# A change to a kernel

A Trainium2 kernel in raw Bass for eight cores. Each change is traced through the code before it is run; then its result is given, and at the end why.

## The inputs

From the reference program:

~~~python
kernel_name = 'mk_vit_tower_cls_d2_tok_img512_r4_559c61'
~~~

The reference program's inputs, by name, type and shape, before any split over the cores:

~~~text
x: float32 [8, 32, 32, 29]
cls_tok: float32 [1, 1, 128]
L0_tok_W: float32 [29, 128]
L0_attn_Wq: float32 [128, 512]
L0_attn_Wk: float32 [128, 512]
L0_attn_Wv: float32 [128, 1024]
L0_attn_Wo: float32 [1024, 128]
L0_attn_bo: float32 [128]
L0_attn_gamma: float32 [128]
L0_attn_beta: float32 [128]
L0_ffn_W_q: float32 [128, 1024]
L0_ffn_keys: float32 [8, 64, 2, 64]
L0_ffn_down_embed: float32 [16384, 128]
L0_ffn_up_embed: float32 [16384, 128]
L1_attn_kernel: float32 [3, 128, 128]
L1_ffn_r_w1: float32 [128, 32]
L1_ffn_r_b1: float32 [32]
L1_ffn_r_w2: float32 [32, 3]
L1_ffn_r_b2: float32 [3]
L1_ffn_wq0: float32 [128, 128]
L1_ffn_wk0: float32 [128, 128]
L1_ffn_wv0: float32 [128, 128]
L1_ffn_wo0: float32 [128, 128]
L1_ffn_wq1: float32 [128, 128]
L1_ffn_wk1: float32 [128, 64]
L1_ffn_wv1: float32 [128, 64]
L1_ffn_wo1: float32 [128, 128]
L1_ffn_wq2: float32 [128, 128]
L1_ffn_wk2: float32 [128, 16]
L1_ffn_wv2: float32 [128, 16]
L1_ffn_wo2: float32 [128, 128]
~~~

## The kernel

This version passes the check below. Parts that the changes do not touch are left out, as marked.

~~~python
import math
from contextlib import ExitStack
import numpy as np
import concourse.bass as bass
from concourse import mybir
FP32 = mybir.dt.float32
I32 = mybir.dt.int32
FR = mybir.dt.float32r
ALU = mybir.AluOpType
ACT = mybir.ActivationFunctionType
AX = mybir.AxisListType.X
CORES = 8
IMAGES = 2
SEQ = 1025
F = 29
D = 128
H0, K0 = 8, 64
NE_HEADS, NKEYS, DKEY, TOPK = 8, 64, 64, 16
H1, K1 = 8, 16
KV_OPTS = (8, 4, 1)
RH = D // 4
T = 114
NT = 9
SP = T * NT
CH = 342
NC = SP // CH
LAST = SEQ - (NT - 1) * T
BANK = 512
RUN = [TOPK // (i + 1) for i in range(TOPK)]
START = [sum(RUN[:i]) for i in range(TOPK)]
NCAND = sum(RUN)
SINGLES = next(i for i in range(TOPK) if RUN[i] == 1)
REMOVED = -3.0e38
UNITS = H0 * NT
CHUNKS = H0 * NC
STREAM = IMAGES * UNITS
ALL_CHUNKS = IMAGES * CHUNKS
RANK0 = 2048
LN_EPS = 1e-5
POST_EPS = 1e-6
MASKED = -1.0e9
TOKENS_SLOT = UNITS - NT
LOOK_SLOT = UNITS + 18
LAST_SLOTS = 12
STATS_SLOT = 11
RSTD_SLOT = STATS_SLOT + NT
NORM_SLOT = 50
SETUP_SLOTS = (37, 38, 40, 41, 46, 47)
HIDDEN_STEP = 3
PAIR_SLOTS = (1, 2, 4)
MOVES = 6
WHOLE_HEADS = range(H0, IMAGES * H0)
SIM_SLOTS = (0, 3, 5)
LOOK_PERIOD = 18
LOOK_STEPS = ((1, 1, 2, 4, 4, 5, 7, 8, 8, 9, 12, 17),
              (6, 6, 7, 10, 10, 11, 14, 16, 17, 18, 21, 25),
              (13, 13, 14, 15, 15, 16, 20, 21, 21, 23, 27, 29))
POOL_STEPS = ((5, 6, 10, 14), (11, 12, 19, 22), (16, 17, 25, 27))
EXP_SLOTS = (7, 13, 18)
def sim_slot(n):
    return LOOK_SLOT + NT * (n // 3) + SIM_SLOTS[n % 3]
def tile_start(t):
    return LOOK_SLOT + LOOK_PERIOD * (t // 3)
def look_steps(slot):
    return [(t, step) for step in range(12) for t in range(NT) if tile_start(t) + LOOK_STEPS[t % 3][step] == slot]
def pool_steps(slot):
    return [(t, step) for step in (3, 2, 0, 1) for t in range(NT) if tile_start(t) + POOL_STEPS[t % 3][step] == slot]
def look_exps(slot):
    return [t for t in range(NT) if tile_start(t) + EXP_SLOTS[t % 3] == slot]
def lookahead_jobs():
    jobs = [(-1, 0, "p", 0, c) for c in range(NC)] + [(-1, 0, "m", 0, c) for c in range(4)]
    for s in range(STREAM + LAST_SLOTS):
        head, r = s // NT, s % NT
        second = 1 if s < UNITS else 2
        if s >= 9 and (s - 9) % 3 == 0 and (s - 9) // 3 < ALL_CHUNKS:
            jobs.append((s, 0, "o", (s - 9) // 3 // NC, (s - 9) // 3))
        if head + 1 < IMAGES * H0:
            if r in PAIR_SLOTS:
                jobs.append((s, 0, "p", head + 1, PAIR_SLOTS.index(r)))
            if r in (6, 7, 8):
                jobs.append((s, second, "v", head + 1, r - 6))
        if s < NC:
            jobs.append((s, second, "v", 0, s))
        if s in SETUP_SLOTS:
            jobs.append((s, 2, "w", 0, SETUP_SLOTS.index(s)))
        if s == TOKENS_SLOT:
            jobs += [(s, second, "t", 0, c) for c in range(NC)]
        if 0 <= s - (LOOK_SLOT - 4) < NC:
            jobs.append((s, second, "x", 0, s - (LOOK_SLOT - 4)))
        if s == LOOK_SLOT - 1:
            jobs.append((s, second, "d", 0, 0))
        jobs += [(s, second, "s", 0, n) for n in range(2 * NT) if sim_slot(n) == s]
    return jobs
JOBS = lookahead_jobs()
FIRST_JOBS = sum(job[0] < 0 for job in JOBS)
def ring_items():
    def maxima(stage):
        p, c = stage // NC, stage % NC
        units = [(g * NT + t) * 2 + j for g in (2 * p, 2 * p + 1) for t in range(3 * c, 3 * c + 3) for j in range(2)]
        return [("max", n, part) for n in units for part in range(NC)]
    items = [(-1,) + item for item in maxima(0)]
    for stage in range(STAGES2):
        after = maxima(stage + 1) if stage + 1 < STAGES2 else []
        slot = NT * stage - 1
        items += [(slot,) + item for item in after[:AHEAD]]
        items += [(slot, "shift", g, stage % NC) for g in (2 * (stage // NC), 2 * (stage // NC) + 1)]
        later = after[AHEAD:]
        items += [(NT * stage + k * NT // len(later),) + item for k, item in enumerate(later)]
    items += [(min(NT * (n + 1) + 2, QUADS + 1), "sum", n, 0) for n in range(STAGES2)]
    items += [(min(NT * (n + 1) + 3, QUADS + 1), "norm", n, 0) for n in range(STAGES2)]
    items += [(min(NT * (NC + c + 1) + 4, QUADS + 1), "out", c, 0) for c in range(NC)]
    return sorted(items, key=lambda item: item[0])
AHEAD = 4
STAGES2 = 2 * NC
PASS1 = 4 * NT * 2
QUADS = 2 * NC * NT
RING = ring_items()
BUILDS = [(kind, g, c) for g in range(4) for kind in "qk" for c in range(NC)]
BUILD_BANKS = 5
def through_ring(*item):
    return 1 + next(r for r in range(len(RING)) if RING[r][1:] == item)
def items_at(slot):
    return [r for r, item in enumerate(RING) if item[0] == slot]
def jobs_at(slot, place):
    return [i for i, job in enumerate(JOBS) if job[:2] == (slot, place)]
def splits_before(i):
    return sum(is_split(job) for job in JOBS[:i])
def is_split(job):
    return job[2] == "p" or (job[2] == "v" and job[3] not in WHOLE_HEADS)
def projections_before(i):
    return sum(job[2] in "pv" for job in JOBS[:i])
def split_units(n):
    return sum(u // NT not in WHOLE_HEADS for u in range(n))
def splits_through(kind, head):
    return splits_before(last_job(kind, head)) + 1
def last_job(kind, head):
    return max(i for i, job in enumerate(JOBS) if job[2:4] == (kind, head))
def job_bank(i):
    return i if i < FIRST_JOBS else 7
def vit_kernel(nc, x, cls_tok, W, Wq, Wk, Wv, Wo, bo, gamma, beta, W_q, keys, down, up, qkv,
               r_w1, r_b1, r_w2, r_b2, wq, wk, wv, wo, pe, out):
    ctx = ExitStack()
    with ctx:
        def sb(name, shape, dt=FP32):
            return ctx.enter_context(nc.sbuf_tensor(name, shape, dt))
        def signal(name):
            return ctx.enter_context(nc.semaphore(name))
        ps = ctx.enter_context(nc.psum_tensor("ps", [128, 8 * BANK], FP32))
        def banks(first, n, p, w):
            return ps[0:p, first * BANK:(first + n) * BANK].rearrange("p (n w) -> p n w", n=n)[:, :, 0:w]
        ident = sb("ident", [128, 128])
        sum_row = sb("sum_row", [128, 128])
        marks = sb("marks", [128, 3, 2, K1])
        mark = sb("mark", [128, 3])
        q_sign = sb("q_sign", [128, 1])
        k_sign = sb("k_sign", [128, 1])
        ones1 = sb("ones1", [1, 128])
        rank_i = sb("rank_i", [T, NT], I32)
        rank = sb("rank", [T, NT])
        base_ = sb("base", [128, NT, D])
        base = base_[0:T, :, :]
        w_tok = sb("w_tok", [F, D])
        w_kq0 = sb("w_kq0", [D, H0, 2 * K0])
        w_vo = sb("w_vo", [D, H0, D])
        w_o0 = sb("w_o0", [D, H0, D])
        bo_t = sb("bo_t", [T, D])
        gamma_t = sb("gamma_t", [T, D])
        beta_t = sb("beta_t", [T, D])
        w_sim = sb("w_sim", [D, 2 * NE_HEADS * NKEYS])
        w_down = sb("w_down", [D, NCAND])
        w_up = sb("w_up", [NCAND, D])
        w_a1 = sb("w_a1", [D, 3, D])
        rw1 = sb("rw1", [D, RH])
        rb1 = sb("rb1", [RH, 1])
        rw2 = sb("rw2", [RH, 3])
        rb2 = sb("rb2", [1, 3])
        routes = sb("routes", [128, 3 * 3 * D + 3 * 2 * D])
        w_all = routes[:, 0:9 * D].rearrange("p (i n) -> p i n", i=3)
        wo_all = routes[:, 9 * D:15 * D].rearrange("p (i g n) -> p i g n", i=3, g=2)
        look_q = routes[:, 0:NE_HEADS * 2 * DKEY]
        look_keysT = routes[:, NE_HEADS * 2 * DKEY:NE_HEADS * (2 * DKEY + NKEYS)]
        prob_first = routes[0:T, 0:4 * NE_HEADS * NCAND].rearrange("p (r h c) -> p r h c", r=4, h=NE_HEADS)
        chosen = sb("chosen", [128, 3 * D + 2 * H1 * 4 * K1])
        w_sel = chosen[:, 0:3 * D]
        w_thrice = chosen[:, 3 * D:].rearrange("p (n h r c) -> p n h r c", n=2, h=H1, r=4)
        xnT_look = chosen[:, 0:SP]
        look_qT = chosen[:, 0:NE_HEADS * 2 * DKEY]
        wo_sel = sb("wo_sel", [128, 2, D])
        xin = sb("xin", [T, NT, F])
        h = sb("h", [T, NT, D])
        h_new = sb("h_new", [T, NT, D])
        xn = sb("xn", [T, NT, D])
        xnT = sb("xnT", [D, SP])
        y = sb("y", [T, NT, D])
        stats = sb("stats", [T, NT, 6])
        mv = sb("mv", [T, NT, 2])
        rst = sb("rst", [T, 4, NT])
        mv_h = sb("mv_h", [T, NT, 2])
        rst_h = sb("rst_h", [T, 1, NT])
        mv_y = sb("mv_y", [T, NT, 2])
        rst_y = sb("rst_y", [T, 1, NT])
        rings = sb("rings", [T, 6, SP])
        ring = rings[:, 0:3, :]
        mring = rings[:, 3:6, :]
        xinT = ring[0:F, 0, :]
        small = sb("small", [128, 64])
        token_sums = sb("token_sums", [128, 2, 3])
        rowmax = sb("rowmax", [T, UNITS])
        rowsum = sb("rowsum", [T, UNITS])
        rrec = sb("rrec", [T, UNITS])
        stage = sb("stage", [128, 2048])
        oT = sb("oT", [D, 2, CH])
        WIDE = 17424
        arena_words = WIDE + 2 * NT * CH + 4 + 560
        arena = nc.lookup_mloc(sb("arena", [128, arena_words])).addr
        def place(name, word, shape, dt=FP32):
            word = (word + 7) // 8 * 8
            words = (math.prod(shape[1:]) + 7) // 8 * 8
            assert word + words <= arena_words
            return nc.alloc_sbuf_tensor_at(name, shape, dt, offset=arena + 4 * word), word + words
        big, o = place("big", 0, [128, WIDE])
        q_high, o = place("q_high", 0, [128, 2, SP], FR)
        q_rest, o = place("q_rest", o, [128, 2, SP], FR)
        k_both, o = place("k_both", o, [128, 2, SP], FR)
        kq_rest, o = place("kq_rest", o, [128, SP], FR)
        kq_high = nc.alloc_sbuf_tensor_at("kq_high", [128, SP], FR, offset=nc.lookup_mloc(base_).addr)
        w_vT = chosen[:, 0:H0 * D].rearrange("p (h n) -> p h n", h=H0)
        at_v = o
        v_high, o = place("v_high", o, [T, 2, NT, D], FR)
        v_whole, _ = place("v_whole", at_v, [T, 2, NT, D])
        value_sb, _ = place("value_sb", o, [T, 2, 3, D])
        v_rest, o = place("v_rest", o, [T, 2, NT, D], FR)
        at_pt = o
        pt_high, o = place("pt_high", o, [T, 2, NT * CH], FR)
        pt_whole, _ = place("pt_whole", at_pt, [T, 2, NT * CH])
        pt_rest, o = place("pt_rest", o, [T, 2, NT * CH], FR)
        q1T = big[:, 0:SP]
        k1T = big[:, SP:2 * SP]
        w_qT = chosen[:, 0:D]
        v1 = big[0:T, 2 * SP:2 * SP + NT * D].rearrange("p (t n) -> p t n", t=NT)
        o = 2 * SP + NT * D
        pt1 = big[0:T, o:o + 2 * SP].rearrange("p (r k q) -> p r k q", r=2, k=NT)
        o = 0
        v2 = big[0:T, o:o + NT * 256].rearrange("p (t h c) -> p t h c", t=NT, h=H1)
        o += NT * 256
        o2T = big[:, o:o + 2 * SP].rearrange("p (g s) -> p g s", g=2)
        o += 2 * SP
        p2 = big[0:T, o:o + 8 * CH].rearrange("p (r j q) -> p r j q", r=4, j=2)
        o = max(o + 8 * CH, 2 * SP + NT * D + 4 * SP)
        q_even, o = place("q_even", o, [T, 4, SP], FR)
        q_odd = nc.alloc_sbuf_tensor_at("q_odd", [T, 4, SP], FR, offset=nc.lookup_mloc(rings).addr)
        q_head = (q_even, q_odd)
        head_rows = (slice(0, 64), slice(64, T))
        k4, o = place("k4", o, [128, 4, SP], FR)
        free_later = o
        qk_high, o = place("qk_high", o, [128, 2, SP], FR)
        mpad, o = place("mpad", o, [T, 4, NT, 128])
        prob_second, o = place("prob_second", free_later, [T, 4, NE_HEADS, NCAND])
        top = sb("top", [T, 2, 2, NE_HEADS, TOPK])
        sims = sb("sims", [T, 2, NE_HEADS * NKEYS])
        cand = stage[0:T, 0:2 * NE_HEADS * NCAND].rearrange("p (r h c) -> p r h c", r=2, h=NE_HEADS)
        left = stage[0:T, 2 * NE_HEADS * NCAND:4 * NE_HEADS * NCAND].rearrange("p (r h c) -> p r h c", r=2, h=NE_HEADS)
        best = sb("best", [T, 2, NE_HEADS, TOPK])
        look_sum = sb("look_sum", [T, 2, NE_HEADS])
# ... lines 265 to 268 left out
        def prob_of(n):
            return (prob_first if n < NT else prob_second)[:, n % 4, :, :]
# ... lines 271 to 286 left out
        STAGES = ("first", "lookup", "second", "argmin", "last")
# ... lines 288 to 376 left out
        NLOAD = [0]
        NLATE = [0]
        LOOKS = 2 * NT
# ... lines 380 to 385 left out
            def load_image(b):
                xb = xs[b, :, :]
                sp.dma_start(xin[1:T, 0, :], xb[0:T - 1, :]).then_inc(x_loaded, 16)
                sp.dma_start(xin[:, 1:NT - 1, :], xb[T - 1:T * (NT - 1) - 1, :]
                             .rearrange("(t p) f -> p t f", p=T)).then_inc(x_loaded, 16)
                sp.dma_start(xin[0:LAST, NT - 1, :], xb[T * (NT - 1) - 1:SEQ - 1, :]).then_inc(x_loaded, 16)
# ... lines 392 to 395 left out
            def load(dst, src):
                NLOAD[0] += 16
                sp.dma_start(dst, src).then_inc(loaded, 16)
# ... lines 399 to 402 left out
            def load_late(dst, src):
                NLATE[0] += 16
                sp.dma_start(dst, src).then_inc(late_loaded, 16)
# ... lines 406 to 422 left out
            def move_parts(head):
                low, high = slice(0, K0), slice(K0, 2 * K0)
                sp.wait_ge(rest_done, splits_before(last_job("p", head)) + 1)
                if head >= 2:
                    sp.wait_ge(score_ps, NT * (head - 1))
                for dst, rows, src, from_rows in ((k_both, low, kq_high, low), (k_both, high, kq_rest, low),
                                                  (q_high, low, kq_high, high), (q_high, high, kq_high, high),
                                                  (q_rest, low, kq_rest, high), (q_rest, high, kq_rest, high)):
                    sp.dma_start(dst[rows, head % 2, :].bitcast(FP32),
                                 src[from_rows, :].bitcast(FP32)).then_inc(moved, 16)
            for head in range(IMAGES * H0):
                move_parts(head)
            def load_routes():
                sp.wait_ge(routes_free, 1)
                for i, nkv in enumerate(KV_OPTS):
                    sp.dma_start(w_all[:, i, 0:D], wq[i]).then_inc(routes_loaded, 16)
                    for hh in range(H1):
                        kv = hh * nkv // H1
                        for first, w in ((D, wk), (2 * D, wv)):
                            sp.dma_start(w_all[:, i, first + K1 * hh:first + K1 * (hh + 1)],
                                         w[i][:, kv * K1:(kv + 1) * K1]).then_inc(routes_loaded, 16)
                        sp.dma_start(wo_all[32 * (hh % 4):32 * (hh % 4) + K1, i, hh // 4, :],
                                     wo[i][hh * K1:(hh + 1) * K1, :]).then_inc(routes_loaded, 16)
            def finish():
                for c in range(NC):
                    first, end = 3 * c, min(3 * c + 3, NT - 1)
                    sp.wait_ge(ring_read, through_ring("out", c, 0))
                    sp.dma_start(out[T * first:T * end, :].rearrange("(t p) d -> p t d", p=T),
                                 y[:, first:end, :]).then_inc(stored, 16)
                sp.dma_start(out[T * (NT - 1):SEQ, :], y[0:LAST, NT - 1, :]).then_inc(stored, 16)
# ... lines 453 to 455 left out
        ROUTE_LOADS = 16 * len(KV_OPTS) * (1 + 3 * H1)
        @block.gpsimd
        def _(pool):
# ... lines 459 to 478 left out
            def link(ins):
                done[0] += 1
                ins.then_inc(pool_seq, 1)
                pool.wait_ge(pool_seq, done[0])
# ... lines 483 to 501 left out
            def weigh(n):
                pool.wait_ge(marked, n + 1)
                pool.wait_ge(cexp_done, n + 1)
                marks_, w = left[:, n % 2, :, :], prob_of(n)
                link(nc.gpsimd.tensor_scalar(marks_, marks_, REMOVED, None, ALU.is_equal))
                nc.gpsimd.tensor_tensor(w, w, marks_, ALU.mult).then_inc(weighed, 1)
            def normalise_weights(n):
                pool.wait_ge(wsum_ready, n + 1)
                w = prob_of(n)
                over = look_over[:, n % 2, :].rearrange("p (g a) -> p g a", a=1)
                nc.gpsimd.tensor_tensor(w, w, over.broadcast_to([T, NE_HEADS, NCAND]),
                                        ALU.mult).then_inc(wnorm_ready, 1)
            def add_values(c):
                pool.wait_ge(values_copied, c - CHUNKS + 1)
                tiles = slice(3 * c % NT, 3 * c % NT + 3)
                nc.gpsimd.tensor_tensor(xn[:, tiles, :], xn[:, tiles, :], value_sb[:, c % 2, :, :],
                                        ALU.add).then_inc(values_added, 1)
            def stream():
                for s in range(STREAM + LAST_SLOTS + LOOK_PERIOD):
                    c = (s - 9) // 3
                    if (s - 9) % 3 == 0 and CHUNKS <= c < ALL_CHUNKS:
                        add_values(c)
                    for t, step in pool_steps(s):
                        if step < 2:
                            candidates(t, (step,))
                        elif step == 2:
                            weigh(t)
                        else:
                            normalise_weights(t)
# ... lines 531 to 559 left out
        def _(act):
            def copy(dst, src):
                return nc.scalar.activation(dst, src, ACT.Copy)
            def normed_T(k, dst, first):
                act.wait_ge(xnT_ps[k], 1)
                copy(dst[:].rearrange("p (c w) -> p c w", c=NC), banks(first, 3, D, CH)).then_inc(xnT_ready[k], 1)
            def summed_T(k, n):
                act.wait_ge(xnT_ps[k], 1)
                last_ = CH * (NC - 1)
                nc.scalar.activation(xnT[:, 0:last_].rearrange("p (c w) -> p c w", c=NC - 1), banks(0, NC - 1, D, CH),
                                     ACT.Copy, accum_out=token_sums[:, n, 0:1]).then_inc(xnT_ready[k], 1)
                nc.scalar.activation(xnT[:, last_:SEQ], ps[:, (NC - 1) * BANK:(NC - 1) * BANK + SEQ - last_],
                                     ACT.Copy, accum_out=token_sums[:, n, 1:2])
                copy(xnT[:, SEQ:SP], ps[:, (NC - 1) * BANK + SEQ - last_:(NC - 1) * BANK + CH]).then_inc(xnT_ready[k], 1)
            def patches(n):
                act.wait_ge(xT_ps, n)
                copy(xinT.rearrange("p (c w) -> p c w", c=NC), banks(0, 3, F, CH)).then_inc(xT_ready, 1)
            def sims_out(n):
                act.wait_ge(sim_ps, n + 1)
                if n >= 2:
                    act.wait_ge(top_ready, n - 1)
                copy(sims[:, n % 2, :], ps[0:T, 7 * BANK:8 * BANK]).then_inc(sim_sb, 1)
            def look_exp(n):
                act.wait_ge(logit_ready, n + 1)
                nc.scalar.activation(prob_of(n), prob_of(n), ACT.Exp).then_inc(cexp_done, 1)
            def look_hidden(n):
                act.wait_ge(hexp_ps, n)
                copy(hexp[:], ps[0:T, 7 * BANK:7 * BANK + NT * NCAND].rearrange(
                    "p (t c) -> p t c", t=NT)).then_inc(hidden_sb, 1)
            def weights_T(n):
                act.wait_ge(wexpT_ps, n)
                copy(wexpT.rearrange("p (c w) -> p c w", c=NC), banks(3, 3, NCAND, CH)).then_inc(wexpT_sb, 1)
            def stream():
                def values_out(c):
                    at = 3 * c % UNITS
                    act.wait_ge(over_sums_ready, c - CHUNKS + 1)
                    act.wait_ge(oproj_done, c + 1)
                    if c >= CHUNKS + 2:
                        act.wait_ge(values_added, c - CHUNKS - 1)
                    for j in range(3):
                        last = nc.scalar.activation(value_sb[:, c % 2, j, :], ps[0:T, 7 * BANK + j * D:7 * BANK + (j + 1) * D],
                                                    ACT.Copy, scale=rrec[:, at + j:at + j + 1])
                    last.then_inc(values_copied, 1)
# ... lines 603 to 639 left out
                for i in jobs_at(-1, 0):
                    high_part(i)
                for s in range(STREAM + LAST_SLOTS):
                    if s < STREAM:
                        act.wait_ge(score_ps, s + 1)
# ... lines 645 to 678 left out
            def second_projections():
                normed_T(2, xnT, 0)
                act.wait_ge(q1_ps, 1)
                nc.scalar.activation(q1T.rearrange("p (c w) -> p c w", c=NC), banks(0, 3, D, CH),
                                     ACT.Copy, scale=0.125).then_inc(q1_act, 1)
                act.wait_ge(q1_ps, 2)
                copy(k1T.rearrange("p (c w) -> p c w", c=NC), banks(3, 3, D, CH)).then_inc(k1_ready, 1)
                act.wait_ge(q1_ps, 3)
                copy(v1.rearrange("p (c j) d -> p c (j d)", c=NC), banks(0, 3, T, 3 * D)).then_inc(q1_act, 1)
            def look_and_attend():
                sims_out(LOOKS)
                sims_out(LOOKS + 1)
                for s in range(NT + 1):
                    u = s - 1
                    if 0 <= u:
                        act.wait_ge(p1T_ps, u + 1)
                        if u >= 2:
                            act.wait_ge(o1_ps, u - 1)
                        copy(pt1[:, u % 2, :, :].rearrange("p (i k) q -> p i (k q)", i=NC),
                             banks(3, 3, T, CH)).then_inc(p1T_sb, 1)
                    if s < NT:
                        act.wait_ge(s1_max, s + 1)
                        if s >= 2:
                            act.wait_ge(p1T_ps, s - 1)
                        nc.scalar.activation(rings[:, 4 + s % 2, 0:SEQ], ps[0:T, 0:SEQ], ACT.Exp,
                                             bias=rowmax[:, s:s + 1], scale=1.0,
                                             accum_out=rowsum[:, s:s + 1]).then_inc(p1_ready, 1)
                    if s + 1 < NT:
                        sims_out(LOOKS + 2 * s + 2)
                        sims_out(LOOKS + 2 * s + 3)
                    if s == HIDDEN_STEP:
                        look_hidden(2)
                    if 0 <= u:
                        look_exp(NT + u)
            def routed_setup():
                summed_T(4, 1)
                act.wait_ge(route_in, 1)
                nc.scalar.activation(small[0:1, 16:19], small[0:1, 13:16], ACT.Exp,
                                     accum_out=small[0:1, 19:20]).then_inc(route_exp, 1)
                for i, (kind, g, c) in enumerate(BUILDS):
                    act.wait_ge(build_ps, i + 1)
                    if i >= 2 * NC:
                        act.wait_ge(build_read, i - 2 * NC + 1)
                    dst = qk_high[:, "qk".index(kind), CH * c:CH * (c + 1)]
                    src = ps[:, i % BUILD_BANKS * BANK:i % BUILD_BANKS * BANK + CH]
                    if kind == "q":
                        copy(dst, src).then_inc(build_high, 1)
                    else:
                        nc.scalar.activation(dst, src, ACT.Identity, bias=mark[:, 2:3],
                                             scale=1.0).then_inc(build_high, 1)
            def result_chunk(gc):
                g, c = gc // NC, gc % NC
                act.wait_ge(pv3_quad, (gc + 1) * NT)
                copy(o2T[:, g, CH * c:CH * (c + 1)], ps[:, 4 * BANK:4 * BANK + CH]).then_inc(o3_sb, 1)
            def routed_attention():
                for m in range(QUADS + 1):
                    if m < QUADS:
                        kk = LAST if m % NT == NT - 1 else T
                        for n in (2 * m, 2 * m + 1):
                            act.wait_ge(s3_ps, n + 1)
                            if n >= 4:
                                act.wait_ge(pv3_quad, n // 2 - 1)
                            nc.scalar.activation(p2[0:kk, n % 4, :, :], banks(2 * (n % 2), 2, kk, CH),
                                                 ACT.Exp).then_inc(p3_ready, 1)
                    if m > 0 and m % NT == 0:
                        result_chunk(m // NT - 1)
            def load(dst, src):
                NLOAD[0] += 16
                act.dma_start(dst, src).then_inc(loaded, 16)
            load(w_vo[:], Wv.rearrange("m (h d) -> m h d", h=H0))
            load(bo_t[:], bass.AP(bo.tensor, 0, [[0, T], [1, D]]))
            load(w_o0[:], Wo.rearrange("(h d) n -> d h n", h=H0))
            patches(1)
            patches(2)
            normed_T(0, xnT, 3)
            stream()
            act.wait_ge(hidden_sb, 1)
            nc.scalar.activation(hexp[:], hexp[:], ACT.Gelu).then_inc(gelu_done, 1)
            weights_T(1)
            second_projections()
            normed_T(1, xnT_look, 0)
            look_and_attend()
            act.wait_ge(hidden_sb, 2)
            nc.scalar.activation(hexp[:], hexp[:], ACT.Gelu).then_inc(gelu_done, 1)
            weights_T(2)
            act.wait_ge(q1_ps, 4)
            copy(w_qT, ps[:, 7 * BANK:7 * BANK + D]).then_inc(q1_act, 1)
            summed_T(3, 0)
            nc.scalar.activation(small[0:1, 62:63], ones1[:, 0:1], ACT.Exp)
            routed_setup()
            routed_attention()
        @block.vector
        def _(dve):
            dve.wait_ge(pool_setup, 2)
            nc.vector.tensor_copy(rank[:], rank_i[:])
            nc.vector.reduce_max(mark[:], marks[:].rearrange("p n j c -> p n (j c)"),
                                 axis=AX).then_inc(dve_setup, 1)
            dve.wait_ge(dve_setup, 1)
            nc.vector.tensor_scalar(q_sign[:], mark[:, 0:1], -1.0, None, ALU.mult)
            nc.vector.tensor_tensor(k_sign[:], mark[:, 2:3], mark[:, 1:2], ALU.subtract).then_inc(dve_setup, 1)
            dve.wait_ge(dve_setup, 2)
            done = [0]
            def link(ins):
                done[0] += 1
                ins.then_inc(dve_seq, 1)
                dve.wait_ge(dve_seq, done[0])
            def stats_of(src):
                for t in range(NT):
                    last = nc.vector.bn_stats(stats[:, t, :], src[:, t, :])
                link(last)
            RSTD_STEPS = 12
            def rstd_step(step, eps):
                r, a, c, v = (rst[:, i, :] for i in range(4))
                if step == 0:
                    for t in range(NT):
                        last = nc.vector.bn_aggr(mv[:, t, :], stats[:, t, :])
                    link(last)
                elif step == 1:
                    link(nc.vector.tensor_scalar_add(v, mv[:, :, 1], eps))
                elif step == 2:
                    link(nc.vector.tensor_scalar(r.bitcast(I32), v.bitcast(I32), -0.5, 1597463007.0,
                                                 ALU.mult, ALU.add))
                elif step % 3 == 0:
                    link(nc.vector.tensor_tensor(a, r, r, ALU.mult))
                elif step % 3 == 1:
                    link(nc.vector.scalar_tensor_tensor(c, a, -0.5, v, ALU.mult, ALU.mult))
                else:
                    link(nc.vector.scalar_tensor_tensor(r, c, 1.5, r, ALU.add, ALU.mult))
            def rstd(eps):
                for step in range(RSTD_STEPS):
                    rstd_step(step, eps)
            def rstd_of(src, eps):
                stats_of(src)
                rstd(eps)
            def normalise(dst, src, first=0, end=NT):
                for t in range(first, end):
                    last = nc.vector.tensor_scalar(dst[:, t, :], src[:, t, :], mv[:, t, 0:1],
                                                   rst[:, 0, t:t + 1], ALU.subtract, ALU.mult)
                return last
            def over_tiles(v):
                return v[:].rearrange("p (a n) -> p a n", a=1).broadcast_to([T, NT, D])
            def wide(v):
                return v[:].rearrange("p (c j) d -> p c (j d)", c=NC)
            def row_max(first, dst):
                return nc.vector.tensor_reduce(dst, ps[0:T, first:first + SEQ], axis=AX, op=ALU.max, negate=True)
            def beside_stream(s):
                if 0 <= s - STATS_SLOT < NT:
                    t = s - STATS_SLOT
                    last = nc.vector.bn_stats(stats[:, t, :], h_new[:, t, :])
                    if t == NT - 1:
                        link(last)
                elif 0 <= s - RSTD_SLOT < RSTD_STEPS:
                    rstd_step(s - RSTD_SLOT, LN_EPS)
                elif 0 <= s - NORM_SLOT < NT:
                    t = s - NORM_SLOT
                    last = normalise(xn, h_new, t, t + 1)
                    if t == NT - 1:
                        last.then_inc(next_ready, 1)
                elif s == TOKENS_SLOT + 3:
                    dve.wait_ge(tokens_ps, NC)
                    nc.vector.tensor_tensor(xn[:], xn[:], over_tiles(bo_t), ALU.add)
                elif s == UNITS + 7:
                    dve.wait_ge(y_added, CHUNKS)
                    stats_of(y)
                    rstd(POST_EPS)
                elif s == UNITS + 8:
                    link(normalise(y, y))
                    dve.wait_ge(late_loaded, NLATE[0])
                    link(nc.vector.tensor_tensor(y[:], y[:], over_tiles(gamma_t), ALU.mult))
                elif s == UNITS + 9:
                    link(nc.vector.tensor_tensor(y[:], y[:], over_tiles(beta_t), ALU.add))
                    link(nc.vector.tensor_tensor(h[:], h[:], y[:], ALU.add))
                elif s == UNITS + 10:
                    stats_of(h)
                elif s == UNITS + 11:
                    rstd(LN_EPS)
                elif s == UNITS + 12:
                    normalise(y, h).then_inc(look_ready, 1)
            def stream():
                dve.wait_ge(loaded, NLOAD[0])
                nc.vector.tensor_tensor(y[:], xn[:], over_tiles(bo_t), ALU.add)
                def rest(i):
                    _, _, kind, head, c = JOBS[i]
                    dve.wait_ge(high_done, projections_before(i) + 1)
                    bank = ps[:, job_bank(i) * BANK:(job_bank(i) + 1) * BANK]
                    if kind == "v":
                        src = v_high[:, head % 2, 3 * c:3 * c + 3, :].rearrange("p t d -> p (t d)")
                        dst = v_rest[:, head % 2, 3 * c:3 * c + 3, :].rearrange("p t d -> p (t d)")
                        whole = bank[0:T, 0:3 * D]
                    else:
                        part = slice(CH * c, CH * (c + 1))
                        src, dst, whole = kq_high[:, part], kq_rest[:, part], bank[:, 0:CH]
                    nc.vector.tensor_tensor(dst, whole, src.bitcast(FP32), ALU.subtract).then_inc(rest_done, 1)
                for i in jobs_at(-1, 0):
                    if is_split(JOBS[i]):
                        rest(i)
                for s in range(STREAM + LAST_SLOTS):
                    for i in jobs_at(s, 0):
                        if is_split(JOBS[i]):
                            rest(i)
                    c = (s - 9) // 3
                    early = (s - 6) // 3
                    if (s - 6) % 3 == 0 and CHUNKS <= early < ALL_CHUNKS:
                        at = 3 * early % UNITS
                        dve.wait_ge(prob_ready, 3 * early + 3)
                        nc.vector.reciprocal(rrec[:, at:at + 3], rowsum[:, at:at + 3]).then_inc(over_sums_ready, 1)
                    if (s - 9) % 3 == 0 and 0 <= c < CHUNKS:
                        at = 3 * c % UNITS
                        link(nc.vector.reciprocal(rrec[:, at:at + 3], rowsum[:, at:at + 3]))
                        dve.wait_ge(oproj_done, c + 1)
                        for j in range(3):
                            t = (3 * c + j) % NT
                            last = nc.vector.scalar_tensor_tensor(
                                y[:, t, :], ps[0:T, 7 * BANK + j * D:7 * BANK + (j + 1) * D],
                                rrec[:, at + j:at + j + 1], y[:, t, :], ALU.mult, ALU.add)
                        last.then_inc(y_added, 1)
                    for t, step in look_steps(s):
                        look_step(t, step)
                    if s < STREAM:
                        dve.wait_ge(score_sb, s + 1)
                        if s >= 3:
                            dve.wait_ge(probT_ps, s - 2)
                        link(nc.vector.tensor_scalar(mring[:, s % 3, 0:SEQ], ring[:, s % 3, 0:SEQ], 0.0,
                                                     MASKED * math.sqrt(K0), ALU.is_equal, ALU.mult))
                        nc.vector.tensor_tensor_reduce(
                            out=mring[:, s % 3, 0:SEQ], in0=ring[:, s % 3, 0:SEQ], in1=mring[:, s % 3, 0:SEQ],
                            scale=-1.0 / math.sqrt(K0), scalar=3.0e38, op0=ALU.add, op1=ALU.min,
                            accum_out=rowmax[:, s % UNITS:s % UNITS + 1]).then_inc(masked, 1)
                    for i in jobs_at(s, 1):
                        if is_split(JOBS[i]):
                            rest(i)
                    u = s - 2
                    if 0 <= u < STREAM and u // NT not in WHOLE_HEADS:
                        c, j = u // 3, u % 3
                        dve.wait_ge(probT_high, u + 1)
                        part = (slice(0, T), slice(None), slice(None), slice(T * j, T * (j + 1)))
                        high = pt_high[:, c % 2, :].bitcast(FP32).rearrange("p (i k q) -> p i k q", i=NC, k=3)
                        dst = pt_rest[:, c % 2, :].rearrange("p (i k q) -> p i k q", i=NC, k=3)
                        nc.vector.tensor_tensor(dst[part],
                                                banks(3, 3, T, CH).rearrange("p i (k q) -> p i k q", k=3),
                                                high[part], ALU.subtract).then_inc(probT_sb, 1)
                    for i in jobs_at(s, 2):
                        if is_split(JOBS[i]):
                            rest(i)
                    beside_stream(s)
            def attended():
                link(nc.vector.tensor_tensor(xn[:], xn[:], over_tiles(gamma_t), ALU.mult))
                link(nc.vector.tensor_tensor(xn[:], xn[:], over_tiles(beta_t), ALU.add))
                link(nc.vector.tensor_tensor(h_new[:], h_new[:], xn[:], ALU.add))
                rstd_of(h_new, LN_EPS)
                normalise(xn, h_new).then_inc(xn_ready[1], 1)
            def best_of_side(n, half):
                src = sims[:, n % 2, :].rearrange("p (g k) -> p g k", k=NKEYS)
                tt = top[:, n // 2 % 2, n % 2, :, :]
                if half == 0:
                    dve.wait_ge(sim_sb, n + 1)
                    for g in range(NE_HEADS):
                        last = nc.vector.max(tt[:, g, 0:8], src[:, g, :])
                    link(last)
                elif half == 1:
                    for g in range(NE_HEADS):
                        last = nc.vector.match_replace(src[:, g, :], tt[:, g, 0:8], src[:, g, :], REMOVED)
                    link(last)
                else:
                    for g in range(NE_HEADS):
                        last = nc.vector.max(tt[:, g, 8:16], src[:, g, :])
                    last.then_inc(top_ready, 1)
            def best_of_tile(t):
                after = [0, 0]
                for half in range(3):
                    for side in range(2):
                        n = 2 * t + side
                        src = sims[:, side, :].rearrange("p (g k) -> p g k", k=NKEYS)
                        tt = top[:, t % 2, side, :, :]
                        if half == 0:
                            dve.wait_ge(sim_sb, n + 1)
                        else:
                            dve.wait_ge(dve_seq, after[side])
                        for g in range(NE_HEADS):
                            if half == 1:
                                last = nc.vector.match_replace(src[:, g, :], tt[:, g, 0:8], src[:, g, :], REMOVED)
                            else:
                                places = slice(4 * half, 4 * half + 8)
                                last = nc.vector.max(tt[:, g, places], src[:, g, :])
                        if half == 2:
                            last.then_inc(top_ready, 1)
                        else:
                            done[0] += 1
                            after[side] = done[0]
                            last.then_inc(dve_seq, 1)
            def mark_best(n, step):
                half = step // 2
                src = (cand if half == 0 else left)[:, n % 2, :, :]
                places = slice(8 * half, 8 * half + 8)
                if step == 0:
                    dve.wait_ge(cand_ready, n + 1)
                for g in range(NE_HEADS):
                    if step % 2 == 0:
                        last = nc.vector.max(best[:, n % 2, g, places], src[:, g, :])
                    else:
                        last = nc.vector.match_replace(left[:, n % 2, g, :], best[:, n % 2, g, places],
                                                       src[:, g, :], REMOVED)
                if step == 3:
                    last.then_inc(marked, 1)
                else:
                    link(last)
            def weight_sums(n):
                dve.wait_ge(weighed, n + 1)
                link(nc.vector.reduce_sum(look_sum[:, n % 2, :], prob_of(n), axis=AX))
                nc.vector.reciprocal(look_over[:, n % 2, :], look_sum[:, n % 2, :]).then_inc(wsum_ready, 1)
            def over_heads(n):
                dve.wait_ge(wnorm_ready, n + 1)
                nc.vector.reduce_sum(wexp[:, n % NT, :], prob_of(n).rearrange("p h c -> p c h"),
                                     axis=AX).then_inc(heads_added, 1)
            def look_step(n, step):
                if step < 6:
                    best_of_side(2 * n + step // 3, step % 3)
                elif step < 10:
                    mark_best(n, step - 6)
                elif step == 10:
                    weight_sums(n)
                else:
                    over_heads(n)
            def expert_weights(n):
                dve.wait_ge(gelu_done, n)
                dve.wait_ge(heads_added, n * NT)
                nc.vector.tensor_tensor(wexp[:], wexp[:], hexp[:], ALU.mult).then_inc(wexp_ready, 1)
            def look_and_attend():
                for s in range(NT + 4):
                    if s < NT:
                        best_of_tile(NT + s)
                        dve.wait_ge(s1_ps, s + 1)
                        row_max(0, rowmax[:, s:s + 1]).then_inc(s1_max, 1)
                    u = s - 2
                    if 0 <= u < NT:
                        link(nc.vector.reciprocal(rrec[:, u:u + 1], rowsum[:, u:u + 1]))
                        dve.wait_ge(o1_ps, u + 1)
                        nc.vector.tensor_scalar(y[:, u, :], ps[0:T, 6 * BANK:6 * BANK + D], rrec[:, u:u + 1], None,
                                                ALU.mult).then_inc(o1_read, 1)
                    if 0 <= s - 1 < NT:
                        for step in range(4):
                            mark_best(NT + s - 1, step)
                    if 0 <= u < NT:
                        weight_sums(NT + u)
                    if 0 <= s - 3 < NT:
                        over_heads(NT + s - 3)
            def both_cases():
                dve.wait_ge(p1T_ps, NT)
                whole = rings[:].rearrange("p r s -> p (r s)")[:, 4 * SP:4 * SP + NT * D].rearrange("p (t d) -> p t d", t=NT)
                link(nc.vector.tensor_tensor(whole, h[:], y[:], ALU.add))
                rstd_of(whole, LN_EPS)
                nc.vector.tensor_copy(mv_y[:], mv[:])
                link(nc.vector.tensor_copy(rst_y[:], rst[:, 0:1, :]))
            def select_case(keep):
                mean, rs = mv[:, :, 0], rst[:, 0, :]
                drop = small[0:T, 30:30 + NT]
                link(nc.vector.tensor_scalar(drop, keep, -1.0, 1.0, ALU.mult, ALU.add))
                nc.vector.tensor_tensor(mv_h[:, :, 0], mv_h[:, :, 0], drop, ALU.mult)
                nc.vector.tensor_tensor(rst_h[:, 0, :], rst_h[:, 0, :], drop, ALU.mult)
                nc.vector.tensor_tensor(mean, mv_y[:, :, 0], keep, ALU.mult)
                link(nc.vector.tensor_tensor(rs, rst_y[:, 0, :], keep, ALU.mult))
                nc.vector.tensor_tensor(mean, mean, mv_h[:, :, 0], ALU.add)
                link(nc.vector.tensor_tensor(rs, rs, rst_h[:, 0, :], ALU.add))
            def add_attended():
                dve.wait_ge(xnT_ready[3], 2)
                nc.vector.tensor_tensor(small[:, 8:9], token_sums[:, 0, 0:1], token_sums[:, 0, 1:2],
                                        ALU.add).then_inc(xsum_ready, 1)
                for n in range(2):
                    dve.wait_ge(ksum_ps, n + 1)
                    nc.vector.tensor_copy(small[:, 6 + n:7 + n], ps[:, 6 * BANK:6 * BANK + 1]).then_inc(ksum_ready, 1)
                keep = small[0:T, 40:40 + NT]
                dve.wait_ge(rs_ps, 1)
                rs, eq = small[0:T, 20:20 + NT], small[0:T, 30:30 + NT]
                link(nc.vector.memset(rs, -3.0e38))
                nc.vector.tensor_scalar(rs[:, 0:NT - 1], ps[0:T, 7 * BANK:7 * BANK + NT - 1], -1.0, None, ALU.mult)
                link(nc.vector.tensor_scalar(rs[0:LAST, NT - 1:NT], ps[0:LAST, 7 * BANK + NT - 1:7 * BANK + NT],
                                             -1.0, None, ALU.mult))
                nc.vector.reduce_max(small[0:T, 2:3], rs, axis=AX).then_inc(rs_part, 1)
                dve.wait_ge(rs_all, 1)
                link(nc.vector.scalar_tensor_tensor(eq, rs, small[0:T, 4:5], rank[:], ALU.is_equal, ALU.mult))
                nc.vector.reduce_max(small[0:T, 3:4], eq, axis=AX).then_inc(rs_part, 1)
                dve.wait_ge(rs_all, 2)
                link(nc.vector.tensor_scalar(keep, rank[:], small[0:T, 5:6], None, ALU.not_equal))
                select_case(keep)
                for t in range(NT):
                    last = nc.vector.scalar_tensor_tensor(h[:, t, :], y[:, t, :], keep[:, t:t + 1], h[:, t, :],
                                                          ALU.mult, ALU.add)
                link(last)
            def routed_setup():
                dve.wait_ge(xnT_ready[4], 2)
                nc.vector.tensor_scalar(small[:, 9:10], token_sums[:, 1, 0:1], token_sums[:, 1, 1:2], 1.0 / SEQ,
                                        ALU.add, ALU.mult).then_inc(mean_ready, 1)
                dve.wait_ge(r1_ps, 1)
                nc.vector.tensor_scalar(small[0:RH, 10:11], ps[0:RH, 6 * BANK:6 * BANK + 1], rb1[:], 0.0,
                                        ALU.add, ALU.max).then_inc(r1_ready, 1)
                dve.wait_ge(r2_ps, 1)
                lg, ex, oh = small[0:1, 13:16], small[0:1, 16:19], small[0:1, 50:53]
                link(nc.vector.tensor_tensor(lg, ps[0:1, 7 * BANK:7 * BANK + 3], rb2[:], ALU.add))
                link(nc.vector.reduce_max(small[0:1, 12:13], lg, axis=AX))
                nc.vector.tensor_scalar(lg, lg, small[0:1, 12:13], None, ALU.subtract).then_inc(route_in, 1)
                dve.wait_ge(route_exp, 1)
                link(nc.vector.reciprocal(small[0:1, 11:12], small[0:1, 19:20]))
                link(nc.vector.tensor_scalar(lg, ex, small[0:1, 11:12], None, ALU.mult))
                link(nc.vector.reduce_max(small[0:1, 12:13], lg, axis=AX))
                link(nc.vector.tensor_scalar(oh, lg, small[0:1, 12:13], None, ALU.is_equal))
                link(nc.vector.tensor_tensor(small[0:1, 54:55], oh[:, 0:1], oh[:, 1:2], ALU.mult))
                link(nc.vector.tensor_tensor(oh[:, 1:2], oh[:, 1:2], small[0:1, 54:55], ALU.subtract))
                link(nc.vector.tensor_tensor(small[0:1, 55:56], oh[:, 0:1], oh[:, 1:2], ALU.add))
                nc.vector.tensor_scalar(oh[:, 2:3], small[0:1, 55:56], -1.0, 1.0, ALU.mult,
                                        ALU.add).then_inc(onehot, 1)
                dve.wait_ge(onehot_ps, 1)
                link(nc.vector.tensor_copy(small[:, 57:60], ps[:, 6 * BANK:6 * BANK + 3]))
                def choose(dst, parts):
                    link(nc.vector.tensor_scalar(dst, parts[0], small[:, 57:58], None, ALU.mult))
                    for i in (1, 2):
                        link(nc.vector.scalar_tensor_tensor(dst, parts[i], small[:, 57 + i:58 + i], dst,
                                                            ALU.mult, ALU.add))
# ... lines 1096 to 1118 left out
            def routed_values():
                dve.wait_ge(pads_zero, 2)
                dve.wait_ge(v2_ps, NC)
                for c in range(NC):
                    last = nc.vector.tensor_copy(
                        v2[:, 3 * c:3 * c + 3, :, 0:K1],
                        ps[0:T, c * BANK:c * BANK + 3 * D].rearrange("p (t h c) -> p t h c", t=3, h=H1))
                last.then_inc(v2_ready, 1)
# ... lines 1127 to 1131 left out
                def of(v):
                    return v[:].rearrange("p (g n) -> p g n", g=4)[:, 2 * p:2 * p + 2, tiles]
# ... lines 1134 to 1172 left out
            def first_tokens(dst, n):
                dve.wait_ge(tok_ready, n)
                nc.vector.tensor_tensor(wide(dst), banks(0, 3, T, 3 * D), wide(base), ALU.add).then_inc(tok_read, 1)
                dve.wait_ge(tok_read, n)
# ... lines 1177 to 1208 left out
        def _(pe_):
            def mm(out_, lhsT, rhs, start=True, stop=True):
                return nc.tensor.matmul(out_, lhsT, rhs, start=start, stop=stop)
# ... lines 1212 to 1235 left out
            def three_chunks(first, lhsT, rhs):
                for c in range(NC):
                    last = mm(ps[0:lhsT.shape[1], (first + c) * BANK:(first + c) * BANK + CH], lhsT,
                              rhs[:, CH * c:CH * (c + 1)])
                return last
            def tokens_T(src, width, first=0):
                for t in range(NT):
                    at = (first + t // 3) * BANK + (t % 3) * T
                    last = nc.tensor.transpose(ps[0:width, at:at + T], src[:, t, :], ident[0:T, 0:T])
                return last
            def by_token(first, xT_, rhs):
                for t in range(NT):
                    at = (first + t // 3) * BANK + (t % 3) * D
                    last = mm(ps[0:T, at:at + D], xT_[:, T * t:T * (t + 1)], rhs)
                return last
            def normed_T(k, first):
                pe_.wait_ge(xn_ready[k], 1)
                tokens_T(y if k == 2 else xn, D, first).then_inc(xnT_ps[k], 1)
                pe_.wait_ge(xnT_ready[k], 1 if k < 3 else 2)
            def patches(n):
                pe_.wait_ge(x_loaded, 48)
                pe_.sem_clear(x_loaded)
                tokens_T(xin, F).then_inc(xT_ps, 1)
                pe_.wait_ge(xT_ready, n)
                pe_.wait_ge(tok_w_loaded, 16)
                by_token(0, xinT, w_tok[:]).then_inc(tok_ready, 1)
            def similarities(n):
                t, side = n // 2 % NT, n % 2
                mm(ps[0:T, 7 * BANK:8 * BANK], xnT_look[:, T * t:T * (t + 1)],
                   w_sim[:, side * BANK:(side + 1) * BANK]).then_inc(sim_ps, 1)
            def expert_output(n):
                pe_.wait_ge(wexp_ready, n)
                pe_.wait_ge(late_loaded, NLATE[0])
                tokens_T(wexp, NCAND, 3).then_inc(wexpT_ps, 1)
                pe_.wait_ge(wexpT_sb, n)
                by_token(3, wexpT, w_up[:]).then_inc(eout_ps, 1)
            def fuse_weights(i, c):
                if c == 2:
                    pe_.wait_ge(fuse_sb, 2)
                first = job_bank(i) * BANK
                for n in range(4):
                    hh = 4 * (c % 2) + n
                    dst = ps[:, first + n * D:first + (n + 1) * D]
                    if c < 2:
                        last = nc.tensor.transpose(dst, w_vo[:, hh, :], ident[:])
                    else:
                        last = mm(dst, w_vT[:, hh, :], w_o0[:, hh, :])
                last.then_inc(fuse_ps, 1)
            def stream():
                def wait_probT(u):
                    if u // NT in WHOLE_HEADS:
                        pe_.wait_ge(probT_high, u + 1)
                    else:
                        pe_.wait_ge(probT_sb, split_units(u + 1))
# ... lines 1290 to 1340 left out
                for i in jobs_at(-1, 0):
                    job(i)
                for s in range(STREAM + LAST_SLOTS):
                    if s < STREAM:
                        head, t = s // NT, s % NT
# ... lines 1346 to 1407 left out
            def look_hidden():
                for t in range(NT):
                    at = 7 * BANK + t * NCAND
                    last = mm(ps[0:T, at:at + NCAND], xnT_look[:, T * t:T * (t + 1)], w_down[:])
                last.then_inc(hexp_ps, 1)
            def more_similarities(n):
                pe_.wait_ge(sim_sb, n)
                similarities(n)
            def second_projections():
                three_chunks(0, w_a1[:, 0, :], xnT).then_inc(q1_ps, 1)
                three_chunks(3, w_a1[:, 1, :], xnT).then_inc(q1_ps, 1)
                pe_.wait_ge(q1_act, 1)
                by_token(0, xnT, w_a1[:, 2, :]).then_inc(q1_ps, 1)
                pe_.wait_ge(q1_act, 2)
# ... lines 1422 to 1496 left out
            def in_thirds(items, split):
                a, b = (len(items) // 3, 2 * len(items) // 3) if split else (0, 0)
                return items[:a], items[a:b], items[b:]
# ... lines 1500 to 1570 left out
_INS = ['x', 'cls_tok', 'L0_tok_W', 'L0_attn_Wq', 'L0_attn_Wk', 'L0_attn_Wv', 'L0_attn_Wo', 'L0_attn_bo',
# ... lines 1572 to 1575 left out
def position_table():
    position = np.arange(2 * (SEQ - 1), dtype=np.float32)[:, None]
    div_term = np.exp(np.arange(0, D, 2, dtype=np.float32) * (-math.log(10000.0) / D))
    pe = np.zeros((2 * (SEQ - 1), D), dtype=np.float32)
    pe[:, 0::2] = np.sin(position * div_term)
    pe[:, 1::2] = np.cos(position * div_term)
    table = np.zeros((SP, D), np.float32)
    table[1:SEQ] = pe[:SEQ - 1]
    return table
def kernel(**inputs):
# ... lines 1586 to 1589 left out
    for name in _INS + ['position_table']:
# ... lines 1591 to 1593 left out
        aps[name] = nc.dram_tensor(f"in_{name}", shape, mybir.dt.from_np(a.dtype), kind="ExternalInput").ap()
    out = nc.dram_tensor("out", (SEQ, D), FP32, kind="ExternalOutput").ap()
# ... lines 1596 to 1604 left out
~~~

## The check

Each version is built for the chip and then run in the instruction-level simulator with its race detector on. The run must end, and the outputs must be finite and agree with the reference within bounds. A version can fail by a data race, a semaphore race, a deadlock, NaN or inf, wrong values, a read of memory that it has not written, or a refusal by the build. The simulator fills memory that was never written with NaN and refuses most reads of bytes that still belong to an earlier tile.

## Change 1, to the kernel above

~~~diff
--- before.py
+++ after.py
@@ -62,11 +62,11 @@
 def tile_start(t):
     return LOOK_SLOT + LOOK_PERIOD * (t // 3)
 def look_steps(slot):
-    return [(t, step) for step in range(12) for t in range(NT) if tile_start(t) + LOOK_STEPS[t % 3][step] == slot]
+    return [(t, step) for step in range(12) for t in range(NT) if tile_start(t) + LOOK_STEPS[t % 3][step] + 1 == slot]
 def pool_steps(slot):
-    return [(t, step) for step in (3, 2, 0, 1) for t in range(NT) if tile_start(t) + POOL_STEPS[t % 3][step] == slot]
+    return [(t, step) for step in (3, 2, 0, 1) for t in range(NT) if tile_start(t) + POOL_STEPS[t % 3][step] + 1 == slot]
 def look_exps(slot):
-    return [t for t in range(NT) if tile_start(t) + EXP_SLOTS[t % 3] == slot]
+    return [t for t in range(NT) if tile_start(t) + EXP_SLOTS[t % 3] + 1 == slot]
 def lookahead_jobs():
     jobs = [(-1, 0, "p", 0, c) for c in range(NC)] + [(-1, 0, "m", 0, c) for c in range(4)]
     for s in range(STREAM + LAST_SLOTS):
@@ -873,6 +873,8 @@
                     if is_split(JOBS[i]):
                         rest(i)
                 for s in range(STREAM + LAST_SLOTS):
+                    for t, step in look_steps(s):
+                        look_step(t, step)
                     for i in jobs_at(s, 0):
                         if is_split(JOBS[i]):
                             rest(i)
@@ -892,8 +894,6 @@
                                 y[:, t, :], ps[0:T, 7 * BANK + j * D:7 * BANK + (j + 1) * D],
                                 rrec[:, at + j:at + j + 1], y[:, t, :], ALU.mult, ALU.add)
                         last.then_inc(y_added, 1)
-                    for t, step in look_steps(s):
-                        look_step(t, step)
                     if s < STREAM:
                         dve.wait_ge(score_sb, s + 1)
                         if s >= 3:
~~~

### Trace

1. Hunks, in the diff's order.
 - `look_steps`: each (t, step) lands one slot later, at `tile_start + LOOK_STEPS + 1`. It drives `look_step` on VectorE: `sims`, `top`, `best`, `left`, `look_sum`, `wexp`, and semaphores `top_ready`, `marked`, `wsum_ready`, `heads_added`.
 - `pool_steps`: one slot later on GpSimd (`candidates`, `weigh`, `normalise_weights`).
 - `look_exps`: one slot later on ScalarE (`look_exp`).
 - VectorE `stream`: the `look_steps(s)` loop is added at the top of the slot body.
 - VectorE `stream`: the same loop is removed from before the masking. No wait goes with it.

2. Constants. UNITS = 8·9 = 72, STREAM = 2·72 = 144, LOOK_SLOT = 90, LAST_SLOTS = 12. The VectorE loop `for s in range(STREAM + LAST_SLOTS)` runs s = 0..155. `tile_start(t)` is 90 for tiles 0–2, 108 for 3–5 and 126 for 6–8.

3. Does a first step now run before its similarities, or `sims_out` before its buffer is read? Simulated slots relative to the base are n=0:0, 1:3, 2:5, 3:9, 4:12, 5:14. The new first steps are at 2, 5, 7, 11, 14, 16, each behind `dve.wait_ge(sim_sb, n + 1)`. Third steps, which raise `top_ready`, are at 3, 6, 8, 12, 15, 17. `sims_out(2)`, tied to slot 5, needs top_ready 1, raised at slot 3. `sims_out(5)`, tied to 14, needs 4, raised at 12. The next group's n=6, at 18, needs 5, raised at 15; n=7, at 21, needs 6, raised at 17. By slot numbers this is no cycle; ScalarE's own stream placement is partly left out.

4. Does the later placement disturb the pool handshake? For tile 0, marking steps 6–9 run at slots 8, 9, 9, 10; GpSimd `weigh` at 11 waits `marked`; VectorE `weight_sums` at 13 waits `weighed`; `normalise_weights` at 15 waits `wsum_ready`; `over_heads` at 18 waits `wnorm_ready`. Both sides moved by one, so their slot distances are unchanged. The waits inside `candidates` are left out.

5. Do the moved VectorE instructions collide with the new neighbours `rest(i)` and the reciprocal? Those use `kq_rest`, `v_rest`, `rrec`, `rowsum` and PSUM; look steps use `sims`, `top`, `best`, `left` and `wexp`. Linked steps wait on `dve_seq`. No shared bytes appear in the printed lines.

6. Does every shifted step still fall within its loop?
 - ScalarE: the last is tile 8 at 126 + 18 + 1 = 145, below 156 if its driver sits in the printed loop's range.
 - GpSimd: the last is 126 + 27 + 1 = 154; its range reaches 173.
 - VectorE: tile 6 step 11 at 126 + 17 + 1 = 144, tile 7 step 11 at 126 + 25 + 1 = 152, tile 8 step 10 at 126 + 27 + 1 = 154, tile 8 step 11 at 126 + 29 + 1 = 156.
 Slot 156 is outside 0..155. Before the change it was 155, exactly the last trip. `look_step(8, 11)`, which is `over_heads(8)`, is no longer issued.

7. What depended on it? `over_heads` is the printed line that does `.then_inc(heads_added, 1)`. Tiles 0..7 give 8. `expert_weights(1)` does `dve.wait_ge(heads_added, n * NT)`, which is 9.

8. Could the second image's `over_heads` in VectorE `look_and_attend` supply the ninth? Its first action, `best_of_tile(9)`, waits `sim_sb` ≥ 19. ScalarE raises that in `sims_out(LOOKS)`, inside its own `look_and_attend`, which follows `weights_T(1)`. That waits `wexpT_ps` ≥ 1, from `expert_output(1)`, which waits `wexp_ready` ≥ 1, raised only by `expert_weights`. So wherever the left-out VectorE main sequence puts the call, the ninth increment sits behind the wait for it. If `expert_weights(1)` comes first, VectorE stops at 8 < 9; if it comes later, `sim_sb` never reaches 19. Either order is a cycle.

9. Could something end the run earlier? The omission is in the Python list and adds no operand or space, so no printed build rule refuses it. The missing write of `wexp[:, 8, :]` would be read only behind the stuck wait. Steps 3 to 5 gave no unordered access in printed code, though the hidden parts of `candidates` leave a small chance of a race.

10. The finding of step 6 is certain on every schedule: one step falls off the end of the VectorE stream, and `heads_added` stays at 8. The forecast is a hang, with VectorE, TensorE and ScalarE waiting after the stream.

Verdict before the run: it deadlocks (chance of passing: 2 in 100).

### Result

The version deadlocked.

~~~text
DeadlockException: Deadlock detected!
simulate(): machine quiescent with 35 timeline(s) still parked — deadlock:
  core 0 I-11463: parked on SemWait { wait: SyncWait { sync_type: semaphore, id: 164, ant_name: Some("wexp_ready"), wait_mode: sem_ge_imm, wait_value: Some(1), wait_reg: None }, receive_overhead_ns: 12 }
  core 0 I-240: parked on SemWait { wait: SyncWait { sync_type: semaphore, id: 200, ant_name: Some("routes_free"), wait_mode: sem_ge_imm, wait_value: Some(1), wait_reg: None }, receive_overhead_ns: 0 }
  core 0 I-2415: parked on SemWait { wait: SyncWait { sync_type: semaphore, id: 165, ant_name: Some("wexpT_ps"), wait_mode: sem_ge_imm, wait_value: Some(1), wait_reg: None }, receive_overhead_ns: 8 }
  core 0 I-5261: parked on SemWait { wait: SyncWait { sync_type: semaphore, id: 158, ant_name: Some("heads_added"), wait_mode: sem_ge_imm, wait_value: Some(9), wait_reg: None }, receive_overhead_ns: 7 }
[cut]
~~~

## Trying a fix

Step 6 found it, and steps 7 and 8 hold: I-5261's `heads_added` ≥ 9 meets eight increments; I-11463's `wexp_ready` and I-2415's `wexpT_ps` follow. The message is cut. VectorE's loop needs slot 156; widening it alone keeps both shifts.

~~~diff
--- before.py
+++ after.py
@@ -873,5 +873,5 @@
                     if is_split(JOBS[i]):
                         rest(i)
-                for s in range(STREAM + LAST_SLOTS):
+                for s in range(STREAM + LAST_SLOTS + 1):
                     for t, step in look_steps(s):
                         look_step(t, step)
~~~

Slot 156 issues only `look_step(8, 11)`: no job, reciprocal, masking or `beside_stream` branch matches it. GpSimd raises the ninth `wnorm_ready` at slot 154, so `heads_added` reaches 9. The relative order of look steps is unchanged. A race against left-out waits, hidden until now by the hang, is the remaining small risk; a pass is likely. Chance of passing: 93 in 100.

The patched version passed the check.

The pass confirms that the missing step was the only fault the check meets; the patched version was not run on a chip. The patch cures the fault: slot 156 issues `look_step(8, 11)`, and the one-slot shift and the earlier place in the slot body both stay. It adds no wait and gives up no overlap. No other loop needs widening in the printed lines: GpSimd's reaches slot 173 against 154.

## Why change 1 failed

The deciding rule comes from the code: a wait for 9 cannot be met when the program issues only 8 increments ahead of it. Before the change the last step fell on slot 155, the last trip, with no slot to spare. The step is absent from the program itself, so a chip would hang too; the Trainium skill's page on debugging hangs names unsatisfiable semaphore waits as a cause. No chip run was made.

The trace in hindsight. The forecast was right. Step 6 decided it, step 7 turned it into a count, and step 8 excluded a ninth increment from the second image. Step 8 left the order of the VectorE calls open; the message settles it, because VectorE is parked on `heads_added`, so `expert_weights(1)` comes first. Steps 3, 4 and 9 rested partly on left-out lines: ScalarE's stream placement and `candidates`. The patched version keeps the same shift, so its pass settles those doubts for the simulator only.

To carry over. When a software pipeline's slot table is shifted later, find for each engine the latest slot over all tiles (tile start plus entry plus offset) and compare it with the last trip of that engine's own loop. Then count the increments still issued against the value that the consumer waits for.
